# A change to a kernel

A Trainium2 kernel in raw Bass. Each change is traced through the code before it is run; then its result is given, and at the end why.

## The inputs

From the reference program:

~~~python
kernel_name = 'mk_seq_preln_d1_jaxref_r8_f338ad'
_drawn_inputs = setup_inputs
def setup_inputs(seed: int=0):
    np.random.seed(seed)
    _w = jnp.asarray
    def _L0_attn_setup():
        import jax, jax.numpy as jnp
        import numpy as np
        B, S, E, H, D = (4, 256, 128, 16, 64)
        def _large_negative_number(dtype):
            return jnp.asarray(-0.7 * jnp.finfo(dtype).max, dtype=dtype)
        key = jax.random.key(seed)
        k1, k2, k3 = jax.random.split(key, 3)
        x = jax.random.normal(k1, (B, S, E), dtype=jnp.float32)
        qkv_w = jax.random.normal(k2, (E, H, 3 * D), dtype=jnp.float32) * (1.0 / np.sqrt(E))
        qkv_b = jnp.zeros((H, 3 * D), dtype=jnp.float32)
        out_w = jax.random.normal(k3, (H, D, E), dtype=jnp.float32) * (1.0 / np.sqrt(H * D))
        out_b = jnp.zeros((E,), dtype=jnp.float32)
        return {'x': x, 'qkv_w': qkv_w, 'qkv_b': qkv_b, 'out_w': out_w, 'out_b': out_b}
    _L0_attn_in = _L0_attn_setup()
    def _L0_ffn_setup():
        import jax, jax.numpy as jnp
        import numpy as np
        TOP_K = 2
        def _ffn(x, gw, uw, dw):
            return jax.nn.silu(x @ gw.T) * (x @ uw.T) @ dw.T
        key = jax.random.key(seed)
        ks = jax.random.split(key, 8)
        w = lambda k, shape: jax.random.normal(k, shape, jnp.float32) * 0.02
        return dict(x=jax.random.normal(ks[0], (4, 256, 128), jnp.float32), gate_w=w(ks[1], (8, 128)), expert_gate=w(ks[2], (8, 352, 128)), expert_up=w(ks[3], (8, 352, 128)), expert_down=w(ks[4], (8, 128, 352)), shared_gate=w(ks[5], (352, 128)), shared_up=w(ks[6], (352, 128)), shared_down=w(ks[7], (128, 352)))
    _L0_ffn_in = _L0_ffn_setup()
    _d = {'L0_attn_x': _L0_attn_in['x'], 'L0_attn_qkv_w': _L0_attn_in['qkv_w'], 'L0_attn_qkv_b': _L0_attn_in['qkv_b'], 'L0_attn_out_w': _L0_attn_in['out_w'], 'L0_attn_out_b': _L0_attn_in['out_b'], 'L0_ffn_gate_w': _L0_ffn_in['gate_w'], 'L0_ffn_expert_gate': _L0_ffn_in['expert_gate'], 'L0_ffn_expert_up': _L0_ffn_in['expert_up'], 'L0_ffn_expert_down': _L0_ffn_in['expert_down'], 'L0_ffn_shared_gate': _L0_ffn_in['shared_gate'], 'L0_ffn_shared_up': _L0_ffn_in['shared_up'], 'L0_ffn_shared_down': _L0_ffn_in['shared_down']}
    _x0 = _d['L0_attn_x']
    _d['L0_attn_x'] = jax.random.normal(jax.random.fold_in(jax.random.key(seed), 1), (1, 2048, 128), dtype=_x0.dtype)
    del _x0
    return _d
def setup_inputs(seed=0):
    import zlib
    import numpy as np
    out = dict(_drawn_inputs(seed))
    spreads = {'L0_attn_qkv_b': (0.0, 0.1), 'L0_attn_out_b': (0.0, 0.1)}
    factors = {'L0_ffn_gate_w': 8.0,
     'L0_ffn_expert_gate': 8.0,
     'L0_ffn_expert_up': 8.0,
     'L0_ffn_expert_down': 8.0,
     'L0_ffn_shared_gate': 5.962,
     'L0_ffn_shared_up': 5.923,
     'L0_ffn_shared_down': 5.963}
    for name, (base, spread) in spreads.items():
        noise = np.random.default_rng([zlib.crc32(name.encode()), seed]).standard_normal(out[name].shape)
        drawn = base * np.exp(spread * noise) if base else spread * noise
        out[name] = jnp.asarray(drawn.astype(out[name].dtype))
    for name, factor in factors.items():
        out[name] = (out[name] * factor).astype(out[name].dtype)
    return out
~~~

## The kernel

This version passes the check below. Parts that the changes do not touch are left out, as marked.

~~~python
from contextlib import ExitStack
import concourse.bass as bass
from concourse import mybir
F32, F32R = mybir.dt.float32, mybir.dt.float32r
F16, BF16, U32 = mybir.dt.float16, mybir.dt.bfloat16, mybir.dt.uint32
ALU, ACT = mybir.AluOpType, mybir.ActivationFunctionType
AX_X = mybir.AxisListType.X
P = 128
T = 2048
BLK = 512
NB = T // BLK
NT = T // P
H, D = 16, 64
PAIRS = H // 2
VW = 2 * D + 1
GROUPS = [(b, p) for b in range(NB) for p in range(2 * (b + 1))]
NG = len(GROUPS)
PRING, STRING, BGRING = 4, 2, 2
LAG = 3
# ... lines 20 to 23 left out
EXPERTS = 8
SHARED = EXPERTS
# ... lines 26 to 29 left out
def spread(units, tasks):
    order, done = [], 0
    for k, unit in enumerate(units):
        order.append(unit)
        upto = -(-len(tasks) * (k + 1) // len(units))
        order += tasks[done:upto]
# ... lines 36 to 42 stand in the diff
        tasks = [("qk", b) for b in range(NB)] + [("v", q) for q in range(4)]
        tasks += [("max", t, c) for t in range(NT) for c in range((t + 4) // 4)]
        cost = {"qk": 1.2, "v": 0.8, "max": 0.6}
        share = [0.55 if GROUPS[n][1] == 2 * GROUPS[n][0] + 1 else 1.0 for n in range(MAX_SLOTS)]
        total = sum(cost[t[0]] for t in tasks)
        room, n = 0.0, -1
        for task in tasks:
            while room < cost[task[0]] / 2:
                n += 1
                room += total * share[n] / sum(share)
            slots[n].append(task)
            room -= cost[task[0]]
        slots[SHIFT_SLOT].append(("shift",))
    if s == 0 and not first:
        slots[3].append(("att_t", 3))
        slots[4].append(("att_y", 3))
    if s == 1:
        for b, n in ((0, 6), (1, 10), (2, 16)):
            slots[n].append(("att_t", b))
            slots[n + 1].append(("att_y", b))
    return slots
def count(slots):
    return sum(map(len, slots))
PROLOGUE = sum((s for s in background(1, False, False)), [])
PROLOGUE = [t for t in PROLOGUE if not t[0].startswith("att")]
# ... lines 68 to 70 left out
TAIL = [("att_t", 3), ("att_y", 3)]
BG_TOTAL = len(PROLOGUE) + N_FIRST + N_LOOP * (PAIRS - 2) + N_LAST + len(TAIL)
assert N_LOOP % BGRING == 0
def bg_base(i, first):
    return len(PROLOGUE) if first else (i - 1) * N_LOOP + (len(PROLOGUE) + N_FIRST)
def bg_bank(k_static):
    return k_static % BGRING
def wait(eng, sem, value):
    if not isinstance(value, int) or value > 0:
        eng.wait_ge(sem, value)
def layer_kernel(nc, x_t, qkv_w, qk_bias_in, v_bias, out_w, out_bias, gate_w_t, ffn_w, out_t):
    ctx = ExitStack()
    with ctx:
        def sb(name, shape, dtype):
            return ctx.enter_context(nc.sbuf_tensor(name, shape, dtype))
        def psum(name, shape, dtype):
            return ctx.enter_context(nc.psum_tensor(name, shape, dtype))
        def sem(name):
            return ctx.enter_context(nc.semaphore(name))
        res = sb("res", [P, T], F32)
        xn = sb("xn", [P, T], F32)
# ... lines 92 to 98 stand in the diff
        v32 = sb("v32", [P, 2, 4, D], F32)
        prob = sb("prob", [P, PRING, 2 * BLK], F32)
        p_hi = sb("p_hi", [P, PRING, 2 * BLK], F16)
        p_lo = sb("p_lo", [P, PRING, 2 * BLK], F16)
        row_max = sb("row_max", [P, NT, NB], F32)
# ... lines 104 to 111 stand in the diff
        w_raw = [sb(f"w_raw{s}", [P, 3 * D], F32) for s in range(2)]
        w_hi = [sb(f"w_hi{s}", [P, 2 * D], F32R) for s in range(2)]
        w_lo = [sb(f"w_lo{s}", [P, 2 * D], F32R) for s in range(2)]
        qk_bias = [sb(f"qk_bias{s}", [P, 1], F32) for s in range(2)]
# ... lines 116 to 127 left out
        gate_w = sb("gate_w", [P, EXPERTS], F32)
        lg = sb("lg", [P, NT, EXPERTS], F32)
        lg_max = sb("lg_max", [P, NT, 1], F32)
        pr = sb("pr", [P, NT, EXPERTS], F32)
# ... lines 132 to 135 left out
        top_w = sb("top_w", [P, NT, 2], F32)
        wsum = sb("wsum", [P, NT, 1], F32)
# ... lines 138 to 144 stand in the diff
        h_lo = sb("h_lo", [P, HRING, BLK], F32R)
        sq = prob[:, 0:2, :].rearrange("p a b -> p (a b)")
        std = prob[:, 2:4, :].rearrange("p a b -> p (a b)")
        pflat = prob[:, :, :].rearrange("p a b -> p (a b)")
# ... lines 149 to 156 stand in the diff
        pv = psum("pv", [P, 2, BLK], F32)
        pv4 = pv[:, :, 0:2 * VW].rearrange("p a (j c) -> p a j c", c=VW)
        mean_bank = [st[:, b // 2, b % 2, :] for b in range(NB)]
        y_bank = [bg[:, 0, :], bg[:, 1, :], pv[:, 0, :], pv[:, 1, :]]
        x_landed, small_landed = sem("x_landed"), sem("small_landed")
        head_w_landed = [sem(f"head_w_landed{s}") for s in range(2)]
        wo_landed, wo_hi_ready, wo_lo_ready = sem("wo_landed"), sem("wo_hi_ready"), sem("wo_lo_ready")
        w_hi_ready, w_lo_ready = sem("w_hi_ready"), sem("w_lo_ready")
        consts, pool_self = sem("consts"), sem("pool_self")
        ones_ready = sem("ones_ready")
        ln_mean, ln_centered, ln_sq, ln_var = sem("ln_mean"), sem("ln_centered"), sem("ln_sq"), sem("ln_var")
        ln_std, ln_rstd, xn_ready = sem("ln_std"), sem("ln_rstd"), sem("xn_ready")
        xn_hi_ready, xn_lo_ready = sem("xn_hi_ready"), sem("xn_lo_ready")
# ... lines 170 to 182 stand in the diff
        w_tok_landed, xw_ready, xw_hi_ready, xw_lo_ready = sem("w_tok_landed"), sem("xw_ready"), sem("xw_hi_ready"), sem("xw_lo_ready")
        e_hi_ready, e_lo_ready = sem("e_hi_ready"), sem("e_lo_ready")
# ... lines 185 to 191 stand in the diff
            if sub_on_pool(n):
                return lo_pool, G_head * pool_per_head + sum(sub_on_pool(k) for k in range(n + 1))
            return lo_dve, G_head * dve_per_head + sum(not sub_on_pool(k) for k in range(n + 1))
        def columns(n):
            b, p = GROUPS[n]
            return (256 if p == 2 * b + 1 else 0), BLK
        def ends_block(n):
            b, p = GROUPS[n]
            return p == 2 * b + 1
        def blk(b):
            return slice(b * BLK, (b + 1) * BLK)
        def tile(t):
            return slice(t * P, (t + 1) * P)
        def max_width(t, c):
            return min(BLK, P * (t + 1) - BLK * c)
        def v_quad(slot, q, lo, hi):
            return v_parts[slot][:, 4 * q:4 * q + 4, lo:hi]
        def pairs(eng, body):
            body(0, True, False)
            with eng.Fori(1, PAIRS - 1) as i:
                body(i, False, False)
            body(PAIRS - 1, False, True)
# ... lines 214 to 222 left out
        def _(sp):
            for b in range(NB):
                sp.dma_start(res[:, blk(b)], x_t[:, blk(b)]).then_inc(x_landed, 16)
            sp.dma_start(obias[:], out_bias).then_inc(small_landed, 16)
            sp.dma_start(gate_w[:], gate_w_t).then_inc(small_landed, 16)
            def head_weights(h, s):
                hs = bass.ds(h, 1)
                sp.dma_start(w_raw[s][:], qkv_w[:, hs, :].rearrange("e h d -> e (h d)")).then_inc(head_w_landed[s], 16)
                sp.dma_start(qk_bias[s][:], qk_bias_in[hs, :, :].rearrange("o p c -> (o p) c")).then_inc(head_w_landed[s], 16)
                sp.dma_start(vb[s][:], v_bias[hs, :].broadcast_to([P, D])).then_inc(head_w_landed[s], 16)
# ... lines 233 to 239 stand in the diff
            head_weights(0, 0)
            head_weights(1, 1)
            dup_and_shift(0, 0, len(PROLOGUE))
            def body(i, first, last):
                base = bg_base(i, first)
                for s in range(2):
                    h = i * 2 + s
                    tasks = sum(background(s, first, last), [])
                    sp.wait_ge(st_ready, h * NG + 1)
                    if s == 0:
                        wait(sp, wo_lo_ready, i)
                        sp.dma_start(wo_raw[:], out_w[bass.ds(i * P, P), :]).then_inc(wo_landed, 16)
# ... lines 252 to 256 left out
            pairs(sp, body)
            def expert_weights(p, s, expert):
                sp.dma_start(e_raw[s][:], ffn_w[bass.ds(expert, 1), :, :].rearrange("o p w -> (o p) w")
                             ).then_inc(e_landed[s], 16)
# ... lines 261 to 267 stand in the diff
                    return
                if not first:
                    sp.wait_ge(xw_ready, p * NB)
                sp.dma_start(w_tok[:], comb_dram[bass.ds(p, 1), :].broadcast_to([P, T])
# ... lines 272 to 274 left out
                sp.wait_ge(e_hi_ready, p + 1)
                sp.wait_ge(e_lo_ready, p + 1)
                expert_weights(p + 2, s, p + 1)
            passes(sp, body)
            for b in range(NB):
                done = (out_copied_act, out_copied_dve)[b % 2]
                sp.wait_ge(done, b // 2 + 1)
                sp.dma_start(out_t[:, blk(b)], xn[:, blk(b)]).then_inc(out_stored, 16)
            sp.wait_ge(out_stored, 16 * NB)
        @block.gpsimd
        def _(pool):
            nc.gpsimd.memset(ones_mean[:], 1.0 / P).then_inc(ones_ready, 1)
            nc.gpsimd.memset(eps[:], EPS).then_inc(consts, 1)
            nc.gpsimd.memset(p_bias[:], P_SCALE_LN).then_inc(consts, 1)
# ... lines 289 to 293 left out
            for i in (ident, ident_bf):
                nc.gpsimd.affine_select(out=i[:], in_=i[:], compare_op=ALU.not_equal, fill=1.0, base=0,
                                        pattern=[[-1, P]], channel_multiplier=1).then_inc(consts, 1)
            nc.gpsimd.affine_select(out=mask_rows[:], in_=mask_rows[:], compare_op=ALU.is_ge, fill=NEG, base=0,
                                    pattern=[[-1, P]], channel_multiplier=1).then_inc(consts, 1)
            nc.gpsimd.affine_select(out=mask_cols[:], in_=mask_cols[:], compare_op=ALU.is_ge, fill=NEG, base=0,
                                    pattern=[[1, P]], channel_multiplier=-1).then_inc(consts, 1)
            for s in range(2):
                nc.gpsimd.memset(v_parts[s][:, :, D:D + 1], 1.0).then_inc(consts, 1)
# ... lines 303 to 315 stand in the diff
                pool.wait_ge(exp_done, G + 1)
                ring = n % PRING
                a = prob[:, ring].rearrange("p (k c) -> p k c", k=2)[:, :, lo:hi]
# ... lines 319 to 335 stand in the diff
                for b in range(NB):
                    act.wait_ge(ln_centered, turn * NB + b + 1)
                    nc.scalar.activation(sq[:, blk(b)], xn[:, blk(b)], ACT.Square).then_inc(ln_sq, 1)
                for b in range(NB):
                    act.wait_ge(ln_var, turn * NB + b + 1)
                    nc.scalar.activation(std[:, blk(b)], y_bank[b], ACT.Sqrt, bias=eps[:]).then_inc(ln_std, 1)
                for b in range(NB):
                    act.wait_ge(xn_ready, turn * NB + b + 1)
                    nc.scalar.copy(xn_hi[:, blk(b)], xn[:, blk(b)]).then_inc(xn_hi_ready, 1)
            def split_head_weights(h, s, landed):
                act.wait_ge(head_w_landed[s], landed)
                nc.scalar.copy(w_hi[s][:], w_raw[s][:, 0:2 * D]).then_inc(w_hi_ready, 1)
# ... lines 348 to 365 stand in the diff
                act.wait_ge(st_ready, G + 1)
                wait(act, p_used, G - PRING + 1)
                src = st[:, n % STRING, :, lo:hi]
                o32 = prob[:, n % PRING].rearrange("p (k c) -> p k c", k=2)[:, :, lo:hi]
# ... lines 370 to 379 stand in the diff
            split_head_weights(1, 1, 48)
            for k, task in enumerate(PROLOGUE):
                background_task(task, k, bg_bank(k), 0, 0)
            def body(i, first, last):
                base, at = bg_base(i, first), bg_base(0 if first else 1, first)
                for s in range(2):
# ... lines 386 to 394 stand in the diff
                            base, at = base + 1, at + 1
                        if n == 10 and not last:
                            split_head_weights(h + 2, s, (i + 2) * 48)
                        if n == 10 and s == 0:
                            act.wait_ge(wo_landed, i * 16 + 16)
# ... lines 400 to 406 stand in the diff
            act.wait_ge(router, 1)
            nc.scalar.activation(pr[:], lg[:], ACT.Exp).then_inc(router_exp, 1)
            for b in range(NB):
                act.wait_ge(comb_t_ready, 1)
                nc.scalar.copy(comb_t[:, blk(b)], mean_bank[b][0:EXPERTS, :]).then_inc(comb_t_copied, 1)
            def expert_hi(p, s, landed):
                act.wait_ge(e_landed[s], landed)
                nc.scalar.copy(e_hi[s][:, 0:3 * FC * P], e_raw[s][:]).then_inc(e_hi_ready, 1)
            def hidden_hi(Q, q):
                act.wait_ge(h_ready, Q + 1)
                wait(act, down_done, Q - HRING + 1)
                nc.scalar.copy(h_hi[:, q % HRING], h32[q % HRING]).then_inc(h_hi_ready, 1)
            expert_hi(0, 1, 16)
            def body(p, s, first, last):
                for q in range(STEPS):
# ... lines 422 to 424 left out
                    if not (first and q == 0):
# ... lines 426 to 428 left out
                    if q == 2:
                        wait(act, down_done, p * STEPS)
                        expert_hi(p + 1, 1 - s, e_count(p, s))
                    if 3 <= q < 3 + NB:
                        b = q - 3
                        act.wait_ge(xw_ready, p * NB + b + 1)
                        nc.scalar.copy(xw_hi[1 - s][:, blk(b)], xw32[:, b % 2]).then_inc(xw_hi_ready, 1)
# ... lines 436 to 439 left out
            for b in (0, 2):
                act.wait_ge(down_done, 8 * STEPS + FC * (b + 1))
                nc.scalar.copy(xn[:, blk(b)], y_bank[b]).then_inc(out_copied_act, 1)
        @block.vector
        def _(dve):
            def layer_norm(turn):
                for b in range(NB):
                    dve.wait_ge(ln_mean, turn * NB + b + 1)
                    nc.vector.tensor_tensor(xn[:, blk(b)], res[:, blk(b)], mean_bank[b], ALU.subtract
                                            ).then_inc(ln_centered, 1)
                for b in range(NB):
                    dve.wait_ge(ln_std, turn * NB + b + 1)
                    nc.vector.reciprocal(std[:, blk(b)], std[:, blk(b)]).then_inc(ln_rstd, 1)
                    dve.wait_ge(ln_rstd, turn * NB + b + 1)
                    nc.vector.tensor_tensor(xn[:, blk(b)], xn[:, blk(b)], std[:, blk(b)], ALU.mult
                                            ).then_inc(xn_ready, 1)
                for b in range(NB):
                    dve.wait_ge(xn_hi_ready, turn * NB + b + 1)
                    nc.vector.tensor_tensor(xn_lo[:, blk(b)], xn[:, blk(b)], xn_hi[:, blk(b)], ALU.subtract
                                            ).then_inc(xn_lo_ready, 1)
            def split_head_weights(h, s):
                dve.wait_ge(w_hi_ready, h + 1)
                nc.vector.tensor_tensor(w_lo[s][:], w_raw[s][:, 0:2 * D], w_hi[s][:], ALU.subtract
                                        ).then_inc(w_lo_ready, 1)
            def background_task(task, k, bank, h, s, maxes, att):
# ... lines 465 to 477 stand in the diff
                    nc.vector.tensor_tensor(v32[:, q % 2], bg[:, bank].rearrange("p (r c) -> p r c", r=4)[:, :, D:P],
                                            vb[s][:].unsqueeze(1).broadcast_to([P, 4, D]), ALU.add
                                            ).then_inc(bg_drained, 1)
                elif task[0] == "max":
                    t, c = task[1:]
                    nc.vector.tensor_reduce(row_max[:, t, c:c + 1], bg[:, bank, 0:max_width(t, c)], AX_X,
                                            ALU.max).then_inc(bg_drained, 1)
                    if (t, c) == (NT - 1, NB - 1):
                        dve.wait_ge(bg_drained, k + 1)
                        nc.vector.tensor_reduce(neg_max[:], row_max[:], AX_X, ALU.max, negate=True
                                                ).then_inc(neg_max_ready, 1)
                elif task[0] == "shift":
# ... lines 490 to 498 stand in the diff
                                            ).then_inc(bg_drained, 1)
            def p_low(h, n):
                G = h * NG + n
# ... lines 502 to 504 left out
                a = prob[:, ring].rearrange("p (k c) -> p k c", k=2)[:, :, lo:hi]
# ... lines 506 to 522 stand in the diff
            layer_norm(0)
            dve.wait_ge(small_landed, 32)
            dve.wait_ge(consts, N_CONST)
            nc.vector.tensor_scalar(res[:], res[:], obias[:, 0:1], None, ALU.add).then_inc(res_ready, 1)
# ... lines 527 to 534 stand in the diff
                    h = i * 2 + s
                    slots = background(s, first, last)
                    for n in range(NG):
                        m = (n - LAG - 1) % NG
                        if ends_block(m) and not (first and s == 0 and m > n):
                            evacuate(h if m < n else h - 1, m, s if m < n else 1 - s)
                        m = (n - 1) % NG
                        units = [None]
                        if not sub_on_pool(m) and not (first and s == 0 and n == 0):
                            units.append((p_low, h if n else h - 1, m))
                        for item in spread(units, slots[n]):
                            if item is None:
                                continue
                            if callable(item[0]):
# ... lines 549 to 554 stand in the diff
                        if n == 10 and s == 0:
                            dve.wait_ge(wo_hi_ready, i + 1)
                            nc.vector.tensor_tensor(wo_lo[:], wo_raw[:], wo_hi[:], ALU.subtract
                                                    ).then_inc(wo_lo_ready, 1)
            pairs(dve, body)
            if not sub_on_pool(NG - 1):
                p_low(H - 1, NG - 1)
            evacuate(H - 1, NG - 1, 1)
            for k, task in zip((BG_TOTAL - 2, BG_TOTAL - 1), TAIL):
                background_task(task, k, bg_bank(k), None, None, None, PAIRS - 1)
# ... lines 565 to 571 left out
            logits = st[:, 0, 0, 0:NT * EXPERTS].rearrange("p (t e) -> p t e", e=EXPERTS)
            nc.vector.tensor_reduce(lg_max[:, :, 0], logits, AX_X, ALU.max).then_inc(router_max, 1)
            dve.wait_ge(router_max, 1)
            own(nc.vector.tensor_tensor(lg[:], logits, lg_max[:].broadcast_to([P, NT, EXPERTS]), ALU.subtract))
            dve.wait_ge(router_exp, 1)
            own(nc.vector.tensor_reduce(pr_sum[:, :, 0], pr[:], AX_X, ALU.add))
            own(nc.vector.reciprocal(pr_sum[:], pr_sum[:]))
            own(nc.vector.tensor_tensor(pr[:], pr[:], pr_sum[:].broadcast_to([P, NT, EXPERTS]), ALU.mult))
# ... lines 580 to 586 left out
            own(nc.vector.scalar_tensor_tensor(out=wsum[:, :, 0], in0=top[:, :, 0], scalar=1e-20, in1=top[:, :, 1],
                                               op0=ALU.add, op1=ALU.add))
            own(nc.vector.reciprocal(wsum[:], wsum[:]))
            own(nc.vector.tensor_tensor(top_w[:], top[:, :, 0:2], wsum[:].broadcast_to([P, NT, 2]), ALU.mult))
            for r in range(2):
                own(nc.vector.tensor_tensor(hot[:, r], iota8[:].broadcast_to([P, NT, EXPERTS]),
                                            top_atf[:, :, r:r + 1].broadcast_to([P, NT, EXPERTS]), ALU.is_equal))
                own(nc.vector.tensor_tensor(hot[:, r], hot[:, r],
                                            top_w[:, :, r:r + 1].broadcast_to([P, NT, EXPERTS]), ALU.mult))
            nc.vector.tensor_tensor(comb[:], hot[:, 0], hot[:, 1], ALU.add).then_inc(comb_ready, 1)
            def expert_lo(p, s):
                dve.wait_ge(e_hi_ready, p + 1)
                nc.vector.tensor_tensor(e_lo[s][:, 0:3 * FC * P], e_raw[s][:], e_hi[s][:, 0:3 * FC * P],
                                        ALU.subtract).then_inc(e_lo_ready, 1)
            def hidden_lo(Q, q):
                dve.wait_ge(h_hi_ready, Q + 1)
                nc.vector.tensor_tensor(h_lo[:, q % HRING], h32[q % HRING], h_hi[:, q % HRING],
                                        ALU.subtract).then_inc(h_lo_ready, 1)
            def weighted_input(p, b):
                if b == 0:
                    dve.wait_ge(w_tok_landed, p * 16 + 16)
                wait(dve, xw_lo_ready, p * NB + b - 1)
                nc.vector.tensor_tensor(xw32[:, b % 2], xn[:, blk(b)], w_tok[:, blk(b)], ALU.mult
                                        ).then_inc(xw_ready, 1)
            def weighted_lo(p, s, b):
                dve.wait_ge(xw_hi_ready, p * NB + b + 1)
                nc.vector.tensor_tensor(xw_lo[s][:, blk(b)], xw32[:, b % 2], xw_hi[s][:, blk(b)], ALU.subtract
                                        ).then_inc(xw_lo_ready, 1)
            expert_lo(0, 1)
            def body(p, s, first, last):
                for q in range(STEPS):
                    Q = p * STEPS + q
                    dve.wait_ge(silu_done, Q + 1)
                    nc.vector.tensor_tensor(h32[q % HRING], silu[q % HRING], st[:, q % 2, 1, :], ALU.mult
                                            ).then_inc(h_ready, 1)
                    if not (first and q == 0):
# ... lines 623 to 633 left out
            for b in (1, 3):
                dve.wait_ge(down_done, 8 * STEPS + FC * (b + 1))
                nc.vector.tensor_copy(xn[:, blk(b)], y_bank[b]).then_inc(out_copied_dve, 1)
        @block.tensor
        def _(pe):
# ... lines 639 to 642 left out
            def layer_norm(turn):
                for b in range(NB):
                    if turn == 0:
                        pe.wait_ge(x_landed, 16 * NB)
                    nc.tensor.matmul(mean_bank[b], ones_mean[:], res[:, blk(b)], start=True, stop=True
                                     ).then_inc(ln_mean, 1)
                for b in range(NB):
                    pe.wait_ge(ln_sq, turn * NB + b + 1)
                    nc.tensor.matmul(y_bank[b], ones_mean[:], sq[:, blk(b)], start=True, stop=True
                                     ).then_inc(ln_var, 1)
            def background_task(task, k, bank, h, s, pair):
                wait(pe, bg_drained, k - BGRING + 1)
                if task[0] == "qk":
                    b = task[1]
                    if b == 0:
                        pe.wait_ge(w_lo_ready, h + 1)
                    mm3(bg[:, bank], w_hi[s][:], w_lo[s][:], xn_hi[:, blk(b)], xn_lo[:, blk(b)], True, True
                        ).then_inc(bg_ready, 1)
                elif task[0] == "v":
                    for r in range(4):
                        mm = nc.tensor.matmul(bg[:, bank, tile(r)], xn[:, tile(4 * task[1] + r)],
                                              w_raw[s][:, D:3 * D], start=True, stop=True)
                    mm.then_inc(bg_ready, 1)
                elif task[0] == "max":
# ... lines 667 to 677 stand in the diff
                    mm.then_inc(bg_ready, 1)
                elif task[0] == "shift":
                    pe.wait_ge(neg_max_ready, h + 1)
# ... lines 681 to 693 stand in the diff
                b, p = GROUPS[n]
                lo, hi = columns(n)
                if k == 0:
                    wait(pe, exp_done, G - STRING + 1)
                if k == 0 and n == 0:
                    pe.wait_ge(shift_landed, h * 16 + 16)
                kt = 2 * p + k
# ... lines 701 to 707 stand in the diff
                    j = kt - 4 * b
                    mm = nc.tensor.matmul(st[:, n % STRING, k, tile(j)], ident_bf[:], mask_cols[:],
# ... lines 710 to 712 left out
            def p_times_v(h, s, n, k):
                b, p = GROUPS[n]
                if k == 0:
                    if n == 0:
                        pe.wait_ge(v_lo_ready, h * 4 + 4)
                    if p == 0:
                        wait(pe, pv_drained, h * NB + b)
                    pe.wait_ge(*lo_sem(h, n))
                kt = 2 * p + k
                for j in range(max(0, kt - 4 * b), 4):
                    out = pv4[:, j // 2, j % 2, :]
                    cols = slice(k * BLK + j * P, k * BLK + (j + 1) * P)
                    nc.tensor.matmul(out, p_hi[:, n % PRING, cols], v_parts[s][:, kt, :],
                                     start=(kt == 0 and j % 2 == 0), stop=False, skip_group_check=True)
                    mm = nc.tensor.matmul(out[:, 0:D + 1], p_lo[:, n % PRING, cols], v_parts[s][:, kt, 0:D + 1],
                                          start=False, stop=(kt == 4 * b + j), skip_group_check=True)
                if k == 1:
                    mm.then_inc(p_used, 1)
# ... lines 731 to 733 left out
            pe.wait_ge(consts, N_CONST)
            for k, task in enumerate(PROLOGUE):
                background_task(task, k, bg_bank(k), 0, 0, None)
            def body(i, first, last):
                base, at = bg_base(i, first), bg_base(0 if first else 1, first)
                for s in range(2):
                    h = i * 2 + s
                    slots = background(s, first, last)
                    for n in range(NG):
                        m = (n - LAG) % NG
# ... lines 744 to 746 left out
                        elif not (first and s == 0):
                            units += [(p_times_v, h - 1, 1 - s, m, 0), (p_times_v, h - 1, 1 - s, m, 1)]
                        for item in spread(units, slots[n]):
                            if callable(item[0]):
                                item[0](*item[1:])
                                continue
                            background_task(item, base, bg_bank(at), h + 1, 1 - s, i if s else i - 1)
                            base, at = base + 1, at + 1
            pairs(pe, body)
            for n in range(NG - LAG, NG):
                for k in range(2):
                    p_times_v(H - 1, 1, n, k)
            for k, task in zip((BG_TOTAL - 2, BG_TOTAL - 1), TAIL):
                background_task(task, k, bg_bank(k), None, None, PAIRS - 1)
            pe.wait_ge(bg_drained, BG_TOTAL)
            layer_norm(1)
            pe.wait_ge(xn_ready, 2 * NB)
            for t in range(NT):
                mm = nc.tensor.matmul(st[:, 0, 0, t * EXPERTS:(t + 1) * EXPERTS], xn[:, tile(t)], gate_w[:],
# ... lines 766 to 768 left out
            for t in range(NT):
                mm = nc.tensor.transpose(mean_bank[t // 4][0:EXPERTS, tile(t % 4)], comb[:, t, :], ident[:])
            mm.then_inc(comb_t_ready, 1)
            pe.wait_ge(ln_std, 2 * NB)
            for b in range(NB):
                nc.tensor.matmul(y_bank[b], ident[:], res[:, blk(b)], start=True, stop=False, skip_group_check=True)
# ... lines 775 to 782 left out
            def body(p, s, first, last):
                pe.wait_ge(e_lo_ready, p + 1)
                for q in range(STEPS):
                    Q = p * STEPS + q
                    b, c = divmod(q, FC)
                    wait(pe, h_ready, Q - 1)
                    g = slice(c * P, (c + 1) * P)
                    u = slice((FC + c) * P, (FC + c + 1) * P)
                    if not first and c == 0:
                        pe.wait_ge(xw_lo_ready, (p - 1) * NB + b + 1)
                    up_hi, up_lo = (xn_hi, xn_lo) if first else (xw_hi[s], xw_lo[s])
                    mm3(st[:, q % 2, 0, :], e_hi[s][:, g], e_lo[s][:, g], xn_hi[:, blk(b)], xn_lo[:, blk(b)],
                        True, True)
                    mm3(st[:, q % 2, 1, :], e_hi[s][:, u], e_lo[s][:, u], up_hi[:, blk(b)], up_lo[:, blk(b)],
# ... lines 797 to 805 left out
def kernel(L0_attn_x, L0_attn_qkv_w, L0_attn_qkv_b, L0_attn_out_w, L0_attn_out_b, L0_ffn_gate_w,
# ... lines 807 to 823 left out
    bias = np.asarray(L0_attn_qkv_b)
# ... lines 825 to 836 left out
    args = [nc.dram_tensor(n, a.shape, mybir.dt.from_np(a.dtype), kind="ExternalInput").ap()
            for n, a in arrays.items()]
    args.append(nc.dram_tensor("out_t", (P, T), F32, kind="ExternalOutput").ap())
# ... lines 840 to 842 left out
~~~

## The check

Each version is built for the chip and then run in the instruction-level simulator with its race detector on. The run must end, and the outputs must be finite and agree with the reference within bounds. A version can fail by a data race, a semaphore race, a deadlock, NaN or inf, wrong values, a read of memory that it has not written, or a refusal by the build. The simulator fills memory that was never written with NaN and refuses most reads of bytes that still belong to an earlier tile.

## Change 1, to the kernel above

~~~diff
--- before.py
+++ after.py
@@ -36,7 +36,7 @@
         done = upto
     return order
 def sub_on_pool(n):
-    return n % 5 != 2
+    return n % 5 not in (1, 3)
 def background(s, first, last):
     slots = [[] for _ in range(NG)]
     if not (last and s == 1):
@@ -92,7 +92,7 @@
         xn_hi = sb("xn_hi", [P, T], F32R)
         xn_lo = sb("xn_lo", [P, T], F32R)
         q_hihi = [sb(f"q_hihi{s}", [P, T], F32R) for s in range(2)]
-        k_hilo = [sb(f"k_hilo{s}", [P, T], F32R) for s in range(2)]
+        k_lohi = [sb(f"k_lohi{s}", [P, T], F32R) for s in range(2)]
         q_lo_shift = [sb(f"q_lo_shift{s}", [P, T], F32R) for s in range(2)]
         k_hi_one = [sb(f"k_hi_one{s}", [P, T], F32R) for s in range(2)]
         v_parts = [sb(f"v_parts{s}", [P, NT, VW], F16) for s in range(2)]
@@ -104,8 +104,10 @@
         neg_max = sb("neg_max", [P, NT], F32)
         shift_row = sb("shift_row", [NT, P], F32R)
         attn = sb("attn", [P, NT, 2 * D], F32)
-        pv_low = sb("pv_low", [P, 4, D], F32)
+        qk32 = sb("qk32", [P, 2, BLK], F32)
+        pv32 = sb("pv32", [P, 4, VW], F32)
         pv_sum = sb("pv_sum", [P, 4, D], F32)
+        att32 = sb("att32", [P, BLK], F32)
         rden = sb("rden", [P, 4, 1], F32)
         att_hi = sb("att_hi", [P, BLK], F32R)
         att_lo = sb("att_lo", [P, BLK], F32R)
@@ -138,7 +140,6 @@
         iota8 = sb("iota8", [P, 1, EXPERTS], F32)
         hot = sb("hot", [P, 2, NT, EXPERTS], F32)
         comb = sb("comb", [P, NT, EXPERTS], F32)
-        comb_t = sb("comb_t", [EXPERTS, T], F32)
         xw32 = sb("xw32", [P, 2, BLK], F32)
         e_raw = [sb(f"e_raw{s}", [P, 3 * FC * P], F32) for s in range(2)]
         h_hi = sb("h_hi", [P, HRING, BLK], F32R)
@@ -149,8 +150,9 @@
         silu = [pflat[:, k * BLK:(k + 1) * BLK] for k in range(HRING)]
         h32 = [pflat[:, (HRING + k) * BLK:(HRING + k + 1) * BLK] for k in range(HRING)]
         e_hi, e_lo = k_hi_one, q_lo_shift
-        xw_hi, xw_lo = q_hihi, k_hilo
+        xw_hi, xw_lo = q_hihi, k_lohi
         w_tok = attn[:, :, :].rearrange("p a b -> p (a b)")
+        comb_t = w_tok[0:EXPERTS, :]
         comb_dram = nc.dram_tensor("comb_dram", [EXPERTS, T], F32, kind="Internal").ap()
         st = psum("st", [P, STRING, 2, BLK], F32)
         bg = psum("bg", [P, BGRING, BLK], F32)
@@ -170,13 +172,14 @@
         res_ready = sem("res_ready")
         st_ready, exp_done = sem("st_ready"), sem("exp_done")
         lo_dve, lo_pool = sem("lo_dve"), sem("lo_pool")
-        p_used, pv_low_ready, pv_drained = sem("p_used"), sem("pv_low_ready"), sem("pv_drained")
+        p_used, rden_ready, pv_drained, attn_ready = sem("p_used"), sem("rden_ready"), sem("pv_drained"), sem("attn_ready")
         evac_self = sem("evac_self")
         bg_ready, bg_drained = sem("bg_ready"), sem("bg_drained")
         qk_hi_ready, qk_dup_landed = sem("qk_hi_ready"), sem("qk_dup_landed")
+        q_lo_ready, k_lo_ready = sem("q_lo_ready"), sem("k_lo_ready")
         v_hi_ready, v_lo_ready = sem("v_hi_ready"), sem("v_lo_ready")
         neg_max_ready, shift_landed = sem("neg_max_ready"), sem("shift_landed")
-        att_hi_ready = sem("att_hi_ready")
+        att_hi_ready, att_lo_ready = sem("att_hi_ready"), sem("att_lo_ready")
         logits_ready, router_max, router, router_exp, comb_ready = sem("logits_ready"), sem("router_max"), sem("router"), sem("router_exp"), sem("comb_ready")
         comb_t_ready, comb_t_copied, comb_stored = sem("comb_t_ready"), sem("comb_t_copied"), sem("comb_stored")
         e_landed = [sem(f"e_landed{s}") for s in range(2)]
@@ -185,7 +188,7 @@
         gu_ready, silu_done, h_ready = sem("gu_ready"), sem("silu_done"), sem("h_ready")
         h_hi_ready, h_lo_ready, down_done = sem("h_hi_ready"), sem("h_lo_ready"), sem("down_done")
         out_copied_act, out_copied_dve, out_stored = sem("out_copied_act"), sem("out_copied_dve"), sem("out_stored")
-        N_CONST = 13
+        N_CONST = 12
         pool_per_head = sum(sub_on_pool(n) for n in range(NG))
         dve_per_head = NG - pool_per_head
         def lo_sem(G_head, n):
@@ -233,7 +236,7 @@
             def dup_and_shift(h, s, shift_count):
                 sp.wait_ge(qk_hi_ready, h * NB + NB)
                 sp.dma_start(q_hihi[s][D:P, :].bitcast(F32), q_hihi[s][0:D, :].bitcast(F32)).then_inc(qk_dup_landed, 16)
-                sp.dma_start(k_hi_one[s][0:D, :].bitcast(F32), k_hilo[s][0:D, :].bitcast(F32)).then_inc(qk_dup_landed, 16)
+                sp.dma_start(k_hi_one[s][0:D, :].bitcast(F32), k_lohi[s][D:P, :].bitcast(F32)).then_inc(qk_dup_landed, 16)
                 sp.wait_ge(bg_drained, shift_count)
                 sp.dma_start(q_lo_shift[s][D:D + 1, :].bitcast(F32),
                              shift_row[:, :].bitcast(F32)).then_inc(shift_landed, 16)
@@ -261,7 +264,7 @@
             expert_weights(0, 1, SHARED)
             expert_weights(1, 0, 0)
             sp.wait_ge(comb_t_copied, 4)
-            sp.dma_start(comb_dram, comb_t[:]).then_inc(comb_stored, 16)
+            sp.dma_start(comb_dram, comb_t).then_inc(comb_stored, 16)
             sp.wait_ge(comb_stored, 16)
             def body(p, s, first, last):
                 if last:
@@ -303,13 +306,23 @@
             nc.gpsimd.memset(row_max[:], -3.0e38).then_inc(consts, 1)
             nc.gpsimd.iota(iota8[:, 0, :], pattern=[[1, EXPERTS]], base=0, channel_multiplier=0,
                            allow_small_or_imprecise_dtypes=True).then_inc(consts, 1)
-            nc.gpsimd.memset(pv_sum[:], 0.0).then_inc(consts, 1)
             def v_low(h, s, q):
                 pool.wait_ge(v_hi_ready, h * 4 + q + 1)
                 nc.gpsimd.tensor_tensor(v_quad(s, q, D + 1, VW), v32[:, q % 2], v_quad(s, q, 0, D),
                                         ALU.subtract).then_inc(v_lo_ready, 1)
-            for q in range(4):
-                v_low(0, 0, q)
+            def background_task(task, k, h, s, pair):
+                if task[0] == "qk":
+                    b = task[1]
+                    pool.wait_ge(qk_hi_ready, h * NB + b + 1)
+                    nc.gpsimd.tensor_tensor(q_lo_shift[s][0:D, blk(b)], qk32[0:D, b % 2], q_hihi[s][0:D, blk(b)],
+                                            ALU.subtract).then_inc(q_lo_ready, 1)
+                elif task[0] == "v":
+                    v_low(h, s, task[1])
+                elif task[0] == "att_t":
+                    pool.wait_ge(att_hi_ready, pair * NB + task[1] + 1)
+                    nc.gpsimd.tensor_tensor(att_lo[:], att32[:], att_hi[:], ALU.subtract).then_inc(att_lo_ready, 1)
+            for task in PROLOGUE:
+                background_task(task, None, 0, 0, None)
             def p_low(h, n):
                 G = h * NG + n
                 lo, hi = columns(n)
@@ -319,17 +332,30 @@
                 b = p_hi[:, ring].rearrange("p (k c) -> p k c", k=2)[:, :, lo:hi]
                 o = p_lo[:, ring].rearrange("p (k c) -> p k c", k=2)[:, :, lo:hi]
                 nc.gpsimd.tensor_tensor(o, a, b, ALU.subtract).then_inc(lo_pool, 1)
+            def normalise(h, s, n):
+                b = GROUPS[n][0]
+                B = h * NB + b
+                pool.wait_ge(rden_ready, B + 1)
+                nc.gpsimd.tensor_tensor(pv_sum[:], pv32[:, :, 0:D], pv32[:, :, D + 1:VW], ALU.add
+                                        ).then_inc(evac_self, 1)
+                pool.wait_ge(evac_self, B + 1)
+                nc.gpsimd.tensor_tensor(attn[:, 4 * b:4 * b + 4, s * D:(s + 1) * D], pv_sum[:],
+                                        rden[:].broadcast_to([P, 4, D]), ALU.mult).then_inc(attn_ready, 1)
             def body(i, first, last):
                 for s in range(2):
                     h = i * 2 + s
                     slots = background(s, first, last)
                     for n in range(NG):
                         for task in slots[n]:
-                            if task[0] == "v":
-                                v_low(h + 1, 1 - s, task[1])
+                            background_task(task, None, h + 1, 1 - s, i if s else i - 1)
+                        m = (n - LAG - 1) % NG
+                        if ends_block(m) and not (first and s == 0 and m > n):
+                            normalise(h if m < n else h - 1, s if m < n else 1 - s, m)
                         if sub_on_pool(n):
                             p_low(h, n)
             pairs(pool, body)
+            normalise(H - 1, 1, NG - 1)
+            background_task(TAIL[0], None, None, None, PAIRS - 1)
         @block.scalar
         def _(act):
             def layer_norm(turn):
@@ -348,18 +374,16 @@
             def background_task(task, k, bank, h, s):
                 if task[0] == "qk":
                     b = task[1]
-                    act.wait_ge(bg_ready, k + 1)
-                    nc.scalar.activation(q_hihi[s][0:D, blk(b)], bg[0:D, bank], ACT.Identity,
-                                         bias=qk_bias[s][0:D, :])
-                    nc.scalar.activation(k_hilo[s][0:D, blk(b)], bg[D:P, bank], ACT.Identity,
-                                         bias=qk_bias[s][D:P, :]).then_inc(qk_hi_ready, 1)
+                    act.wait_ge(bg_drained, k + 1)
+                    nc.scalar.copy(q_hihi[s][0:D, blk(b)], qk32[0:D, b % 2])
+                    nc.scalar.copy(k_lohi[s][D:P, blk(b)], qk32[D:P, b % 2]).then_inc(qk_hi_ready, 1)
                 elif task[0] == "v":
                     q = task[1]
                     act.wait_ge(bg_drained, k + 1)
                     nc.scalar.copy(v_quad(s, q, 0, D), v32[:, q % 2]).then_inc(v_hi_ready, 1)
                 elif task[0] == "att_t":
-                    act.wait_ge(bg_ready, k + 1)
-                    nc.scalar.copy(att_hi[:], bg[:, bank]).then_inc(att_hi_ready, 1)
+                    act.wait_ge(bg_drained, k + 1)
+                    nc.scalar.copy(att_hi[:], att32[:]).then_inc(att_hi_ready, 1)
             def exps(h, n):
                 G = h * NG + n
                 lo, hi = columns(n)
@@ -370,10 +394,6 @@
                 o16 = p_hi[:, n % PRING].rearrange("p (k c) -> p k c", k=2)[:, :, lo:hi]
                 nc.scalar.activation(o32, src, ACT.Exp, bias=p_bias[:], scale=D ** -0.5)
                 nc.scalar.activation(o16, src, ACT.Exp, bias=p_bias[:], scale=D ** -0.5).then_inc(exp_done, 1)
-            def evacuate(h, n):
-                act.wait_ge(p_used, h * NG + n + 1)
-                nc.scalar.copy(pv_low[:].rearrange("p (a j) d -> p a j d", a=2),
-                               pv4[:, :, :, D + 1:VW]).then_inc(pv_low_ready, 1)
             act.wait_ge(consts, N_CONST)
             layer_norm(0)
             split_head_weights(0, 0, 48)
@@ -386,9 +406,6 @@
                     h = i * 2 + s
                     slots = background(s, first, last)
                     for n in range(NG):
-                        m = (n - LAG - 1) % NG
-                        if ends_block(m) and not (first and s == 0 and m > n):
-                            evacuate(h if m < n else h - 1, m)
                         exps(h, n)
                         for task in slots[n]:
                             background_task(task, base, bg_bank(at), h + 1, 1 - s)
@@ -400,7 +417,6 @@
                             wait(act, bg_drained, base)
                             nc.scalar.copy(wo_hi[:], wo_raw[:]).then_inc(wo_hi_ready, 1)
             pairs(act, body)
-            evacuate(H - 1, NG - 1)
             k = BG_TOTAL - 2
             background_task(TAIL[0], k, bg_bank(k), None, None)
             layer_norm(1)
@@ -465,13 +481,9 @@
                 dve.wait_ge(bg_ready, k + 1)
                 if task[0] == "qk":
                     b = task[1]
-                    dve.wait_ge(qk_hi_ready, h * NB + b + 1)
-                    nc.vector.scalar_tensor_tensor(out=q_lo_shift[s][0:D, blk(b)], in0=bg[0:D, bank],
-                                                   scalar=qk_bias[s][0:D, :], in1=q_hihi[s][0:D, blk(b)],
-                                                   op0=ALU.add, op1=ALU.subtract)
-                    nc.vector.scalar_tensor_tensor(out=k_hilo[s][D:P, blk(b)], in0=bg[D:P, bank],
-                                                   scalar=qk_bias[s][D:P, :], in1=k_hilo[s][0:D, blk(b)],
-                                                   op0=ALU.add, op1=ALU.subtract).then_inc(bg_drained, 1)
+                    wait(dve, q_lo_ready, h * NB + b - 1)
+                    nc.vector.tensor_scalar(qk32[:, b % 2], bg[:, bank], qk_bias[s][:, 0:1], None, ALU.add
+                                            ).then_inc(bg_drained, 1)
                 elif task[0] == "v":
                     q = task[1]
                     wait(dve, v_lo_ready, h * 4 + q - 1)
@@ -490,9 +502,8 @@
                     wait(dve, shift_landed, h * 16)
                     nc.vector.tensor_copy(shift_row[:], bg[0:NT, bank, 0:P]).then_inc(bg_drained, 1)
                 elif task[0] == "att_t":
-                    dve.wait_ge(att_hi_ready, att * NB + task[1] + 1)
-                    nc.vector.tensor_tensor(att_lo[:], bg[:, bank], att_hi[:], ALU.subtract
-                                            ).then_inc(bg_drained, 1)
+                    wait(dve, att_lo_ready, att * NB + task[1])
+                    nc.vector.tensor_copy(att32[:], bg[:, bank]).then_inc(bg_drained, 1)
                 elif task[0] == "att_y":
                     b = task[1]
                     nc.vector.tensor_tensor(res[:, blk(b)], res[:, blk(b)], bg[:, bank], ALU.add
@@ -506,17 +517,23 @@
                 b = p_hi[:, ring].rearrange("p (k c) -> p k c", k=2)[:, :, lo:hi]
                 o = p_lo[:, ring].rearrange("p (k c) -> p k c", k=2)[:, :, lo:hi]
                 nc.vector.tensor_tensor(o, a, b, ALU.subtract).then_inc(lo_dve, 1)
+            def key_low(h, s, b):
+                dve.wait_ge(qk_hi_ready, h * NB + b + 1)
+                nc.vector.tensor_tensor(k_lohi[s][0:D, blk(b)], qk32[D:P, b % 2], k_lohi[s][D:P, blk(b)],
+                                        ALU.subtract).then_inc(k_lo_ready, 1)
+            def after(h, s, task, queue):
+                if queue:
+                    key_low(h, s, queue.pop())
+                if task[0] == "qk":
+                    queue.append(task[1])
             def evacuate(h, n, s):
                 b = GROUPS[n][0]
                 B = h * NB + b
-                dve.wait_ge(pv_low_ready, B + 1)
-                nc.vector.reciprocal(rden[:].rearrange("p (a j) o -> p a j o", a=2), pv4[:, :, :, D:D + 1])
-                nc.vector.tensor_tensor(pv_sum[:].rearrange("p (a j) d -> p a j d", a=2), pv4[:, :, :, 0:D],
-                                        pv_low[:].rearrange("p (a j) d -> p a j d", a=2), ALU.add
-                                        ).then_inc(evac_self, 1)
-                dve.wait_ge(evac_self, B + 1)
-                nc.vector.tensor_tensor(attn[:, 4 * b:4 * b + 4, s * D:(s + 1) * D], pv_sum[:],
-                                        rden[:].broadcast_to([P, 4, D]), ALU.mult).then_inc(pv_drained, 1)
+                wait(dve, attn_ready, B)
+                dve.wait_ge(p_used, h * NG + n + 1)
+                nc.vector.tensor_copy(pv32[:].rearrange("p (a j) c -> p a j c", a=2), pv4).then_inc(pv_drained, 1)
+                dve.wait_ge(pv_drained, B + 1)
+                nc.vector.reciprocal(rden[:], pv32[:, :, D:D + 1]).then_inc(rden_ready, 1)
             for s in range(2):
                 nc.vector.memset(k_hi_one[s][D:D + 1, :].bitcast(F32), 1.0).then_inc(consts, 1)
             dve.wait_ge(x_landed, 16 * NB)
@@ -527,8 +544,10 @@
             dve.wait_ge(res_ready, 1)
             split_head_weights(0, 0)
             split_head_weights(1, 1)
+            queue = []
             for k, task in enumerate(PROLOGUE):
                 background_task(task, k, bg_bank(k), 0, 0, None, None)
+                after(0, 0, task, queue)
             def body(i, first, last):
                 base, at = bg_base(i, first), bg_base(0 if first else 1, first)
                 for s in range(2):
@@ -549,6 +568,7 @@
                                 item[0](*item[1:])
                                 continue
                             background_task(item, base, bg_bank(at), h + 1, 1 - s, None, i if s else i - 1)
+                            after(h + 1, 1 - s, item, queue)
                             base, at = base + 1, at + 1
                         if n == 10 and not last:
                             split_head_weights(h + 2, s)
@@ -667,11 +687,13 @@
                     t, c = task[1:]
                     if (t, c) == (0, 0):
                         pe.wait_ge(qk_dup_landed, h * 32 + 32)
+                        pe.wait_ge(q_lo_ready, h * NB + NB)
+                        pe.wait_ge(k_lo_ready, h * NB + NB)
                     width = max_width(t, c)
                     wide = max(256, width)
                     diagonal = c == t // 4
                     mm = nc.tensor.matmul(bg[:, bank, 0:wide], q_hihi[s][:, tile(t)],
-                                          k_hilo[s][:, c * BLK:c * BLK + wide], start=True, stop=not diagonal)
+                                          k_lohi[s][:, c * BLK:c * BLK + wide], start=True, stop=not diagonal)
                     if diagonal:
                         mm = nc.tensor.matmul(bg[:, bank, width - P:width], ident_bf[:], mask_rows[:],
                                               start=False, stop=True)
@@ -681,13 +703,13 @@
                     nc.tensor.transpose(bg[0:NT, bank, 0:P], neg_max[:], ident[:]).then_inc(bg_ready, 1)
                 elif task[0] == "att_t":
                     b = task[1]
-                    pe.wait_ge(pv_drained, (pair * 2 + 1) * NB + b + 1)
+                    pe.wait_ge(attn_ready, (pair * 2 + 1) * NB + b + 1)
                     for r in range(4):
                         mm = nc.tensor.transpose(bg[:, bank, tile(r)], attn[:, 4 * b + r, :], ident[:])
                     mm.then_inc(bg_ready, 1)
                 elif task[0] == "att_y":
                     pe.wait_ge(wo_lo_ready, pair + 1)
-                    pe.wait_ge(bg_drained, k)
+                    pe.wait_ge(att_lo_ready, pair * NB + task[1] + 1)
                     mm3(bg[:, bank], wo_hi[:], wo_lo[:], att_hi[:], att_lo[:], True, True).then_inc(bg_ready, 1)
             def scores(h, s, n, k):
                 G = h * NG + n
@@ -701,7 +723,7 @@
                 out = st[:, n % STRING, k, lo:hi]
                 q = slice(b * BLK + lo, b * BLK + hi)
                 diagonal = kt >= 4 * b
-                nc.tensor.matmul(out, k_hilo[s][:, tile(kt)], q_hihi[s][:, q], start=True, stop=False)
+                nc.tensor.matmul(out, k_lohi[s][:, tile(kt)], q_hihi[s][:, q], start=True, stop=False)
                 mm = nc.tensor.matmul(out, k_hi_one[s][0:D + 1, tile(kt)], q_lo_shift[s][0:D + 1, q],
                                       start=False, stop=not diagonal)
                 if diagonal:
~~~

### Trace

1. Hunks in order.
   - `sub_on_pool`: residues 0, 2, 4 go to Pool, 1 and 3 to DVE.
   - `k_hilo` becomes `k_lohi`: hi half in partitions 64-127, lo half in 0-63.
   - New SBUF: `qk32` (two slots of 512), `pv32`, `att32`. `pv_low` goes, and `comb_t` becomes a view of `w_tok`.
   - Semaphores: `rden_ready`, `attn_ready`, `q_lo_ready`, `k_lo_ready`, `att_lo_ready` are added. `pv_low_ready` goes, and `N_CONST` is 12.
   - SP: the key DMA source is `k_lohi[s][D:P]`, and the `comb_t` operand changes.
   - Pool: gains `background_task` (qk, v, att_t) and `normalise`, and loses the `pv_sum` memset.
   - ACT: copies from `qk32` and `att32` after `bg_drained`; its `evacuate` goes.
   - DVE: drains PSUM to `qk32` and `att32`; `key_low`, `after` and a new `evacuate` come in.
   - PE: new waits on `q_lo_ready`, `k_lo_ready`, `attn_ready`, `att_lo_ready`.

2. Constants: is `N_CONST = 12` consistent? Exactly one incrementing instruction goes, `memset(pv_sum[:], 0.0).then_inc(consts, 1)`, so 13 becomes 12. `pv_sum` is now written whole by the Pool add before the multiply reads it. The count agrees.

3. Can the `qk32` ring be overwritten early? For h=0, b=2, DVE waits `q_lo_ready` >= 1, so Pool has finished b=0. Pool b=0 had waited `qk_hi_ready` >= 1, which ACT's second copy increments after both copies. The third reader is `key_low`. After qk 1, `after` pops 0 and runs `key_low(0)`, then appends 1, so `key_low(0)` stands before qk 2 in DVE's FIFO queue. At b=3 the wait is 2 and `key_low(1)` has been issued. All three readers are covered.

4. Does PE get complete low parts? Max (0,0) waits `q_lo_ready` and `k_lo_ready` at h*4+4. `key_low(3)` runs after the task that follows qk 3. The list puts four v tasks between the last qk and the first max, so it does not wait behind that max. The DVE inputs `qk32[D:P]` and `k_lohi[s][D:P]` both start at partition 64, so the Trainium skill's different-quadrant hang for two SBUF inputs does not arise. The output at partition 0 is a shift of start only.

5. Algebra of scores: partitions 0-63 hold k_lo against q_hi, and 64-127 hold k_hi against the duplicated q_hi. The second matmul uses `k_hi_one`, loaded from `k_lohi[s][D:P]`, the hi half. The sum keeps the same three products.

6. Evacuation: DVE at block B waits `attn_ready` >= B and `p_used`, copies `pv4` into `pv32`, waits `pv_drained` >= B+1, then writes `rden` and increments `rden_ready`. Pool's `normalise` waits `rden_ready` >= B+1, adds, waits `evac_self` >= B+1, multiplies and increments `attn_ready`. `pv32` and `rden` are rewritten only after `attn_ready` counts the previous block. No Pool instruction touches PSUM, since `pv32` is SBUF. The chain is ordered, provided Pool reaches each `normalise`.

7. Does Pool always reach it? The Pool loop runs `background_task` for every task in `slots[n]` first and only then `normalise`. NG = 2+4+6+8 = 20, LAG = 3, m = (n-4) % 20. Blocks end at m = 1, 5, 11, 19, so `normalise` stands in slots 5, 9, 15 and, for the last block, slot 3 of the next head. The att_t slots when s == 1 are `(0, 6), (1, 10), (2, 16)`, each one slot after its `normalise`. Those three are in a workable order.

8. Block 3: `slots[3].append(("att_t", 3))` for s == 0 and not first. In that slot n=3, m=19, so both items share the slot. Take i=1, h=2, s=0. Pool first runs att_t with pair = 0 and b = 3: `pool.wait_ge(att_hi_ready, pair * NB + task[1] + 1)` is a wait for 4. Blocks 0, 1, 2 of pair 0 have given 3 increments; the fourth must come from att_t 3 itself.

9. Who supplies that fourth increment? ACT does, in `nc.scalar.copy(att_hi[:], att32[:])`, after `act.wait_ge(bg_drained, k + 1)`. DVE raises `bg_drained` once per task in order, and for this task only after `bg_ready` reaches k+1. PE raises `bg_ready` after its transposes, which stand behind `pe.wait_ge(attn_ready, (pair * 2 + 1) * NB + b + 1)` = 4+3+1 = 8.

10. Who brings `attn_ready` to 8? Only `normalise` increments it, once per block. Head 0 gives 4, head 1 blocks 0 to 2 give 3, so 7. The eighth is `normalise(h - 1, 1, 19)`, B = 1*4+3 = 7, in slot 3 of h=2. On Pool it follows the att_t of step 8. Is it perhaps skipped or placed elsewhere? The guard `not (first and s == 0 and m > n)` is true because first is false, and the call after `pairs` is for H-1 only. So Pool waits for ACT, ACT for DVE, DVE for PE, PE for `attn_ready` 8, and that waits for Pool. Pool's own queue holds the increment behind the wait, and no other instruction increments either semaphore.

11. Could the wait be met early by a larger count? `att_hi_ready` grows by one per att_t, and later att_t tasks follow this one on PE and ACT. `bg_drained` cannot run ahead either, since DVE and PE take background tasks in one order and `key_low` does not increment it. Nothing breaks the cycle.

12. Does the first pair avoid it? With first true and s == 0 no att tasks are appended, and s == 1 uses slots 6, 10, 16. So the run passes heads 0 and 1 and stops in head 2, slot 3. The tail is ordered soundly: `normalise(H - 1, 1, NG - 1)` precedes `TAIL[0]` there.

13. Remaining places: `att32` is reused only after `att_lo_ready`, and `att_y` waits for the same semaphore. `comb_t` lies in `w_tok` partitions 0-7, and SP waits `comb_stored` before loading `w_tok`. `lo_sem` recomputes its counts from the changed `sub_on_pool`, the same function both engines use. No earlier race shows in the printed lines; lines left out around `w_raw` reloads cannot be checked.

14. Weighing: the only fault found is the cycle of steps 8 to 10, which does not depend on timing and is met on every schedule at pair 1, slot 3. Nothing found in heads 0 and 1 comes before it. The forecast is a hang, with Pool waiting for `att_hi_ready` 4 and PE for `attn_ready` 8.

Verdict before the run: it deadlocks (chance of passing: 3 in 100).

### Result

The version failed with a data race.

~~~text
RaceCondition: Single-core race (core 0)
WRITE(qk32) without proper synchronization with prior op READ(qk32) which is DVE instruction #24, but this WRITE is only synchronized with DVE instructions through #22.
Prior Instruction I-2119 : DVE TensorTensor wait:S[qk_hi_ready]>=1 out=[dt.float32r@k_lohi0_set:[[2048, 64], [1, 512]]] in=[dt.float32@qk32_set+65536:[[1024, 64], [1, 512]], dt.float32r@k_lohi0_set+131072:[[2048, 64], [1, 512]]] op=AluOpType.subtract  update:S[k_lo_ready]++1
Current Instruction I-2122 : DVE TensorScalarPtr wait:S[q_lo_ready]>=1 out=[dt.float32@qk32_set:[[1024, 128], [1, 512]]] in=[dt.float32@bg_set:[[1024, 128], [1, 512]], dt.float32@qk_bias0_set:[[1, 128], [1, 1]]] op0=AluOpType.add reverse0=False op1=AluOpType.bypass reverse1=False apply_transpose=False is_tensor_scalar_addr=False is_scalar_tensor_tensor=False is_tensor_tensor_scan=False negate_second_output=False  update:S[bg_drained]++1
~~~

## Trying a fix

The message names two DVE instructions. I-2119 is `key_low(0, 0, 0)`, reading slot 0 of `qk32`; I-2122, the drain of qk 2, rewrites that slot. Its `q_lo_ready` >= 1 covers Pool and ACT, but not #24. The change added `key_low` as a third reader; queue position alone, accepted by step 3, does not prove its read complete. The drain of block b must also wait for `key_low` of b - 2, hence `k_lo_ready` >= h * NB + b - 1. The previous task's `after` issues that reader, so the wait can be met; across heads, h * NB - 1 and h * NB name old blocks 2 and 3. Separately, the cycle of steps 8 to 10 remains: `normalise` must precede Pool's `att_t` in slot 3.

~~~diff
--- before.py
+++ after.py
@@ -347,9 +347,9 @@
                     slots = background(s, first, last)
                     for n in range(NG):
-                        for task in slots[n]:
-                            background_task(task, None, h + 1, 1 - s, i if s else i - 1)
                         m = (n - LAG - 1) % NG
                         if ends_block(m) and not (first and s == 0 and m > n):
                             normalise(h if m < n else h - 1, s if m < n else 1 - s, m)
+                        for task in slots[n]:
+                            background_task(task, None, h + 1, 1 - s, i if s else i - 1)
                         if sub_on_pool(n):
                             p_low(h, n)
@@ -483,4 +483,5 @@
                     b = task[1]
                     wait(dve, q_lo_ready, h * NB + b - 1)
+                    wait(dve, k_lo_ready, h * NB + b - 1)
                     nc.vector.tensor_scalar(qk32[:, b % 2], bg[:, bank], qk_bias[s][:, 0:1], None, ALU.add
                                             ).then_inc(bg_drained, 1)
~~~

The drain now waits for every reader of its `qk32` slot. Moving `normalise` first gives PE `attn_ready` 8 before Pool waits for `att_hi_ready` 4. Its own wait is met by DVE's `evacuate`, which stands first in the same slot and needs only PE work of the slot before, so no new cycle appears. No buffer or increment is added. The risk left is another race past qk 2 that the first message hid, or one resting on left-out reload lines. Chance of passing: 84 in 100.

The patched version passed the check.

The run confirms that the patched version, which was not run on a chip, is free of the reported race and ends. The `k_lo_ready` wait cures that fault. The Pool move was not tested alone; it also puts Pool's tasks behind `normalise` in slot 3 when `s` is 1, which had no cycle. The forecast's "needs only PE work of the slot before" is false: `evacuate` also waits for `attn_ready` >= B, from an earlier Pool `normalise`.

## Why change 1 failed

The deciding rule comes from the message: the race detector does not take DVE queue order alone as ordering a write after an earlier DVE read. A semaphore wait or an explicit drain has to cover the read.

Before the change there was no `qk32`. ACT and DVE read `bg` directly, and PE's `wait(pe, bg_drained, k - BGRING + 1)` guarded the reuse of the bank.

For the reported pair the chip is probably unharmed. In the Trainium skill's VectorE model, an instruction whose SBUF input starts in another quadrant than the last SBUF read is held until earlier Vector instructions finish. Here `key_low` starts at partition 64 and `qk_bias` at 0. This is a model and was not run on a chip.

The trace in hindsight. Step 3 went wrong: "`key_low(0)` stands before qk 2 in DVE's FIFO queue ... All three readers are covered." Pool's read and ACT's read were tied to semaphores, but the DVE read was closed on issue order alone. `evacuate` shows the contrast: `wait(dve, attn_ready, B)` also orders the previous block's `reciprocal`, through `rden_ready` and Pool.

Step 12's "the run passes heads 0 and 1" and step 13's "No earlier race shows" fall with it, as the race is met in the prologue. Step 14's forecast of a hang, and the verdict that repeats it, are wrong for the same reason.

The cycle of steps 8 to 10 recounts correctly, but the race stopped the simulator before it could be met. The patched version does not have it: in slot 3 Pool runs `normalise` before `att_t` 3. No run had the race cured and the cycle still in place, so the hang itself was never observed.

To carry over. When a change adds a reused buffer that its own writing engine also reads, list every reader of a slot and check that each, the same-engine reader included, is covered before the rewrite by a semaphore wait, directly or through a chain of waits, or, for the same-engine reader, by an explicit drain. One wait may cover several readers, as `q_lo_ready` covers Pool and ACT here. A stall found later in the run does not rank first until the prologue's slot reuse has been checked in this way.
